# A change to a kernel

A Trainium2 kernel in raw Bass. Each change is traced through the code before it is run; then its result is given, and at the end why.

## The inputs

From the reference program:

~~~python
kernel_name = 'mk_vit_tower_cls_d2_tok_img768_r4_fc6875'
~~~

The reference program's inputs, by name, type and shape:

~~~text
x: float32 [8, 1, 256, 256]
cls_tok: float32 [1, 1, 192]
L0_tok_w: float32 [192, 1024]
L0_tok_b: float32 [192]
L0_attn_Wq: float32 [192, 192]
L0_attn_Wk: float32 [192, 192]
L0_attn_Wv: float32 [192, 192]
L0_attn_Wo: float32 [192, 192]
L0_ffn_w_fc: float32 [192, 6144]
L0_ffn_w_proj: float32 [6144, 192]
L0_ffn_w_gate: float32 [192, 8]
L1_attn_w_qkv: float32 [576, 192]
L1_attn_b_qkv: float32 [576]
L1_attn_w_proj: float32 [192, 192]
L1_attn_b_proj: float32 [192]
L1_ffn_router_w: float32 [16, 192]
L1_ffn_w1: float32 [192, 3072]
L1_ffn_w2: float32 [3072, 192]
~~~

## The kernel

This version passes the check below. Parts that the changes do not touch are left out, as marked.

~~~python
from contextlib import ExitStack
import concourse.bass as bass
from concourse import mybir
F32 = mybir.dt.float32
BF16 = mybir.dt.bfloat16
F32R = mybir.dt.float32r
I32 = mybir.dt.int32
ALU = mybir.AluOpType
ACT = mybir.ActivationFunctionType
X = mybir.AxisListType.X
XY = mybir.AxisListType.XY
B, D, PATCH = 8, 192, 64
S = PATCH + 1
KC, DC = 2, 96
DM = 2 * (D - 128)
NT = 5
HALF = 4 * S
NH, HD, HC = 12, 16, 6
TOKK = 8
EPS = 1e-5
HT = 128
MAGIC = 12582912.0
QMAX, SMIN = 255.0, 1e-8
# ... lines 24 to 29 left out
TWICE = 2 * 12
SLOT = 32
def build(nc, t):
    with ExitStack() as ctx:
        def sb(name, shape, dt=F32):
            return ctx.enter_context(nc.sbuf_tensor(name, shape, dt))
        def sem(name):
            return ctx.enter_context(nc.semaphore(name))
        PB = [ctx.enter_context(nc.psum_tensor(f"bank{i}", [128, 512], F32)) for i in range(8)]
        class Area:
            def __init__(self, name, words):
                self.raw, self.at, self.words = sb(name, [128, words]), 0, words
            def take(self, p, shape):
                n = 1
                for d in shape:
                    n *= d
                assert self.at + n <= self.words
                flat = self.raw[0:p, self.at:self.at + n]
                self.at += n
                names = "abcd"[:len(shape)]
                return flat.rearrange(f"p ({' '.join(names)}) -> p {' '.join(names)}", **dict(zip(names[1:], shape[1:])))
# ... lines 51 to 54 left out
        patches, w_tok = embed_in[:, :, 0:B * PATCH], embed_in[:, :, B * PATCH:]
        tok_bias = sb("tok_bias", [128, D])
        score_area = Area("score_area", ROWS * S)
        attn1_area = Area("attn1_area", 3 * KC * B * S + B * D + 2 * B * S + 8 * D)
        hidden_area = Area("hidden_area", ROWS * S)
        w_l0 = score_area.take(DC, [4, KC, D])
        w_gate0 = sb("w_gate0", [128, KC, E0])
        w_gate1 = sb("w_gate1", [128, KC, E1])
        ident = sb("ident", [128, 128])
# ... lines 64 to 67 left out
        xn = sb("xn", [128, NT, 128 + DM])
        xt = sb("xt", [128, KC, B * S])
        bn6 = sb("bn6", [128, NT, 6])
        mv = sb("mv", [128, NT, 2])
        var_eps = sb("var_eps", [128, NT])
        std = sb("std", [128, NT])
        rstd = sb("rstd", [128, NT])
        newton = sb("newton", [128, NT])
        shift = sb("shift", [128, NT])
# ... lines 77 to 84 stand in the diff
        rsum = sb("rsum", [128, NT])
        rinv = sb("rinv", [128, NT])
        left = sb("left", [128, NT, E1])
        comb0 = sb("comb0", [128, NT, E0])
        comb1 = sb("comb1", [128, NT, E1])
        raw_area = Area("raw_area", 2 * (KC * T0 * HT + T0 * D))
        fc_raw = raw_area.take(128, [2, KC, T0 * HT])
        pj_raw = raw_area.take(128, [2, T0, D])
# ... lines 93 to 110 left out
        row_pick = sb("row_pick", [128, E0 + E1])
        zeros = sb("zeros", [128, HALF], BF16)
        comb_dram = [nc.dram_tensor(f"comb{y}_dram", (n, B * S), F32).ap() for y, n in enumerate((E0, E1))]
        fold = sb("fold", [128, DM // 2])
        wq_raw = attn1_area.take(DC, [8, D])
        wq_amax = sb("wq_amax", [DC, 8])
        wq_scale = sb("wq_scale", [DC, 8])
        wq_inv = sb("wq_inv", [DC, 8])
        wq_int = score_area.take(DC, [8, D])
        w_qkv_t = sb("w_qkv_t", [DC, KC, 6 * DC], F32R)
        w_proj_t = sb("w_proj_t", [DC, KC, D], BF16)
        b_qkv = sb("b_qkv", [DC, 6])
        b_proj = sb("b_proj", [128, D])
        proj_scale = sb("proj_scale", [128, D])
# ... lines 125 to 168 left out
        def col(name, n=1):
# ... lines 170 to 172 left out
            at, w = columns[name]
            return c[:, at:at + w]
        def colp(name, p, i=0):
            at, _ = columns[name]
            return c[0:p, at + i:at + i + 1]
# ... lines 178 to 181 left out
        for name in ("exp_t", "exp_r", "exp_g", "exp_f", "s2", "s2_inv", "s2_z", "s2_lo", "s2_hi", "ratio"):
            col(name, 3)
        tok_in = [sem(f"tok_in{k}") for k in range(TOKK)]
# ... lines 185 to 190 stand in the diff
        raw_in = [sem(f"raw_in{s}") for s in range(2)]
        w_hi_done = [sem(f"w_hi_done{s}") for s in range(2)]
        w_lo_done = [sem(f"w_lo_done{s}") for s in range(2)]
        dve_done = sem("dve_done")
        act_done = sem("act_done")
        tok_mm = sem("tok_mm")
        ident_ready = sem("ident_ready")
        mv_ready = sem("mv_ready")
# ... lines 199 to 206 left out
        xt_dve = sem("xt_dve")
        pair_mm = sem("pair_mm")
# ... lines 209 to 221 stand in the diff
        gate_turn = sem("gate_turn")
        soft_in = sem("soft_in")
# ... lines 224 to 242 left out
        h_done = sem("h_done")
        wint_ready = sem("wint_ready")
        wint_t_mm = sem("wint_t_mm")
        wint_t_ready = sem("wint_t_ready")
# ... lines 247 to 300 left out
        def cls_cols(cols):
            return pairs(cols)[:, :, 0:2 * S:2 * S - 1]
        def patch_at(b):
            return 1 if b % 2 == 0 else 0
        def half(fm, kc, n):
            return fm[:, kc, 4 * n:4 * n + 4, :]
# ... lines 307 to 314 left out
        def rows(i):
            return 128 if i < 4 else B
        CHUNKS = [(0, 14), (14, 26), (26, 38), (38, 50)]
        TURN_BANKS = [(1, 2), (3, 0), (1, 2), (3, 0)]
# ... lines 319 to 321 left out
        SUMS = [2, 3, 4, 5]
# ... lines 323 to 330 left out
        LOAD_TILES = [T0] * E0 + [4] * 6
        LOADS = len(LOAD_TILES)
# ... lines 333 to 341 left out
        def entries_of(y, x):
            order = ENTRIES[y]
            at = order.index(("h", x))
            return order[at - 1:at + 1] if TILES[y][x].first and TILES[y][x].made else order[at:at + 1]
        def first_tile(y, turn):
            return next(x for x, tile in enumerate(TILES[y]) if tile.turn == turn)
# ... lines 348 to 350 left out
        def tiles_to(y, load):
            return sum(LOAD_TILES[E0 * y:load + 1])
        K_HEADS_ACT = (4, 5)
        block = ctx.enter_context(nc.Block())
        @block.sync
# ... lines 356 to 362 stand in the diff
            for s in range(2):
                load(s, t["fc0"][s], t["pj0"][s], T0)
            def comb_to_dram(y):
                sp.wait_ge(comb_t_ready, 2 * (y + 1))
                sp.dma_start(comb_dram[y], comb_t[0:(E0, E1)[y], :]).then_inc(comb_out, 16)
                sp.wait_ge(comb_out, 16 * (y + 1))
            def token_weights(y, turn):
                if turn >= 4:
                    sp.wait_ge(weighted[y], 2 * first_tile(y, turn - 3))
                row = TILES[y][first_tile(y, turn)].expert
                sp.dma_start(tok_w[turn % 4], comb_dram[y][row].partition_broadcast(128)).then_inc(tok_w_in[turn % 4], 16)
            def load0(n):
                sp.wait_ge(w_lo_done[n % 2], 4 * (n // 2))
                load(n % 2, t["fc0"][n], t["pj0"][n], T0)
            def load1(n):
                sp.wait_ge(w_lo_done[n % 2], 4 * ((E0 + n) // 2))
                if n == 1:
                    sp.wait_ge(pv_cls_mm, 1)
                    sp.wait_ge(e_ready, len(CHUNKS))
# ... lines 382 to 397 left out
            for b in range(B):
                lo = (b % 2) * PATCH
                if b % 4 == 0:
                    sp.wait_ge(h_done, 4 + b // 4)
                sp.dma_start(t["out"][b, 1:S, :], h[lo:lo + PATCH, b // 2, :]).then_inc(out_done, 16)
            sp.wait_ge(h_done, 6)
            sp.dma_start(t["out"][:, 0, :], h[0:B, 4, :]).then_inc(out_done, 16)
# ... lines 405 to 426 stand in the diff
                ones = v_pairs[64 * parity:64 * parity + 64, :, parity::2, :, HD:HD + 1]
                pool.memset(ones, 1.0).then_inc(v1_ones, 1)
            pool.wait_ge(sum_act, 2)
            pool.wait_ge(sum_dve, 2)
            pool.wait_ge(v1_ones, 2)
# ... lines 432 to 438 stand in the diff
                        pool.tensor_tensor(v_last[:, i, q::2, b, 0:HD], v_raw[:, 2 * i + b], own[:, q::2].broadcast_to([LR, HC, HD]),
                                           ALU.mult).then_inc(v_last_ready, 1)
                pool.tensor_scalar(v_last[:, i, :, :, HD], own.broadcast_to([LR, NH, 2]), 1.0, 0.0, ALU.mult,
# ... lines 442 to 444 left out
            pool.tensor_scalar(sc[:, a:z, :], sc[:, a:z, :], col("alpha"), MAGIC, ALU.mult, ALU.add).then_inc(last_t_ready, 1)
            for n, (a, z) in enumerate(CHUNKS[:-1]):
# ... lines 447 to 450 left out
        def _(pe):
            def wait_xt(r):
                pe.wait_ge(xt_act, 4 * (r + 1))
                pe.wait_ge(xt_dve, 2 * (r + 1))
            def transpose_x(r):
                for i in range(NT):
# ... lines 457 to 459 left out
                    for j in range(KC):
                        at = (i % 2) * 256 + j * 128 if i < 4 else j * B
# ... lines 462 to 465 left out
            def fill(n, bank=7):
                for _ in range(n):
                    pe.matmul(PB[bank][:, 0:HALF], zeros[:, 0:128], zeros[:], start=True, stop=True, skip_group_check=True)
# ... lines 469 to 471 left out
            def mm_kc(out, lhs, rhs):
                for kc in range(KC):
                    last = pe.matmul(out, lhs(kc), rhs(kc), start=(kc == 0), stop=(kc == KC - 1))
                return last
            def gate(r, w, n):
                wait_xt(r)
                pe.wait_ge(gates_in, 48)
                for m in range(2):
                    mm_kc(PB[3 + m][0:n, 0:HALF], lambda kc: w[0:(128, DM // 2)[kc], kc, 0:n],
                          lambda kc: xt[0:(128, DM // 2)[kc], kc, m * HALF:(m + 1) * HALF]).then_inc(gate_mm, 1)
# ... lines 482 to 487 left out
            def split3(out, lhs, rhs, start, stop):
                for n, (a, b) in enumerate(((0, 0), (0, 1), (1, 0))):
                    mm = pe.matmul(out, lhs[a], rhs[b], start=start and n == 0, stop=stop and n == 2,
                                   skip_group_check=True)
                return mm
            def comb_turn(layer, n_exp):
                pe.wait_ge(comb_ready, layer + 1)
                for i in range(NT):
                    n = rows(i)
                    out = PB[2][0:n_exp, i * 128:(i + 1) * 128] if i < 4 else PB[3][0:n_exp, 0:B]
                    last = pe.transpose(out, (comb0, comb1)[layer][0:n, i, :], ident[0:n, 0:n])
                last.then_inc(comb_mm, 1)
# ... lines 500 to 509 stand in the diff
                tiles = TILES[y]
                def entry(kind, x):
                    k = ENTRIES[y].index((kind, x))
                    if kind == "h" and tiles[x].j == 0:
                        pe.wait_ge(w_lo_done[tiles[x].slot], 4 * (tiles[x].load // 2) + 2)
                    for n in range(2):
                        if k >= 2:
                            pe.wait_ge(entry_out[y], 2 * k - 3 + n)
                        out, tok = PB[PAIRS[k % 2][n]][:, 0:HALF], slice(n * HALF, (n + 1) * HALF)
                        if kind == "w":
                            e = tiles[first_tile(y, x)].expert + (0, E0)[y]
                            mm = pe.matmul(out, row_pick[:, e:e + 1].broadcast_to([128, 128]), comb_t[:, tok],
                                           start=True, stop=True)
                        else:
# ... lines 524 to 526 left out
                            pe.matmul(out, fc_hi[:, s, 1, cols], x_mix[:, tok], start=False, stop=False,
                                      skip_group_check=True)
                            mm = pe.matmul(out, fc_lo[:, s, 1, cols], x_mix[:, tok], start=False,
                                           stop=True, skip_group_check=True)
                        mm.then_inc(entry_mm[y], 1)
                def project(x):
# ... lines 533 to 535 left out
                    for n in range(2):
# ... lines 537 to 540 left out
                        for part, hidden in enumerate((hid_hi, hid_lo)):
                            mm = pe.matmul(PB[SUMS[2 + n]][:, 0:HALF], pj_tails[:, s, j],
                                           hidden[:, x % 3, tok], start=x == 0 and part == 0, stop=part == 1,
                                           skip_group_check=True)
# ... lines 545 to 555 left out
            def turn_back(layer):
                for i in range(NT):
# ... lines 558 to 560 left out
                    out, at = PB[(0, 1, 6)[i // 2]][0:rows(i)], (i % 2) * D
                    pe.transpose(out[:, at:at + 128], tile_tokens(xt, 0, i), ident[:])
                    last = pe.matmul(out[:, at + 128:at + D], tile_tokens(xt, 1, i), fold[:], start=True, stop=True)
                    if i % 2 or i == 4:
                        last.then_inc(back_mm, 1)
            def statistics(r, stat, n, p):
                pe.wait_ge(stat_ready, r + 1)
                pe.transpose(PB[6][0:n, 0:p], stat, ident[0:p, 0:p]).then_inc(stat_t, 1)
# ... lines 569 to 590 stand in the diff
            for j in range(KC):
                for n in range(2):
                    mm_kc(PB[2 * j + n][0:DC, 0:HALF], lambda kc: w_qk[:, kc, j * DC:(j + 1) * DC],
# ... lines 594 to 633 stand in the diff
            for j in range(6):
                for n in range(2):
# ... lines 636 to 641 stand in the diff
                                           x[0:DC, kc, n * HALF:(n + 1) * HALF], start=kc + part == 0, stop=kc + part == 2)
                    mm.then_inc(qkv_mm, 1)
            statistics(0, stat_q[:].rearrange("p a j -> p (a j)"), 12, DC)
            def turn_v():
                own = [ident_bf[0:DC, 0:DC].rearrange("p (h q d) -> p h q d", q=2, d=HD)[:, :, q] for q in range(2)]
                pe.wait_ge(v_int_ready, 1)
                pe.wait_ge(ident_ready, 1)
                for n in range(2):
                    for what in range(3):
                        bank = PB[2 * what + n]
                        for b in range(4 * n, 4 * n + 4):
                            for kc in range(KC):
                                v = qkv_int[:, 4 + kc, b, :]
                                if what == 0:
                                    at = (b % 4) * D + kc * DC
                                    last = pe.transpose(bank[:, :].bitcast(BF16)[0:S, at:at + DC], v, ident_bf[0:DC, 0:DC])
                                elif what == 1:
                                    at = ((b % 4) * KC + kc) * (DC // 2)
                                    pe.matmul(bank[0:64, at:at + DC // 2], v[:, 1:S], own[0], start=True, stop=True)
                                    last = pe.matmul(bank[64:128, at:at + DC // 2], v[:, 0:S - 1], own[1], start=True, stop=True)
                                else:
                                    at = ((b % 4) * KC + kc) * (DC // 2)
# ... lines 664 to 669 left out
            for b in range(B):
                lo = SLOT * (b % 4)
# ... lines 672 to 676 left out
            for i in range(4):
                for kc in range(KC):
# ... lines 679 to 681 left out
                    bank = PB[2 + g % 6]
                    for b in (2 * i, 2 * i + 1):
                        lo = (b % 2) * PATCH
# ... lines 685 to 690 left out
            def turn_rows(c):
# ... lines 692 to 702 left out
                for g, bank in enumerate(TURN_BANKS[c]):
                    for k in ((0, 1, 2, 3), (4, 5))[g]:
                        at = (k % 4) * 128
# ... lines 706 to 723 left out
            def times_v_cls():
                for b in range(B):
                    for kc in range(KC):
                        at = (2 * b + kc) * TWICE
# ... lines 728 to 745 left out
            for i in range(4):
                for kc in range(KC):
                    at = (i % 2) * 256 + kc * 128
# ... lines 749 to 760 left out
            fill(46, 1)
            pe.wait_ge(mv_ready, 4)
            fill(14, 1)
            transpose_x(3)
            fill(4)
            gate(3, w_gate1, E1)
            wait_split_x(3)
            ffn(1, E1)
# ... lines 769 to 784 stand in the diff
                                   bias=shift[:, i:i + 1]).then_inc(xn_act, 1)
                    if r % 2:
                        act.activation(xn[:, i, D:], h[:, i, 128:D], ACT.Identity, scale=rstd[:, i:i + 1],
                                       bias=shift[:, i:i + 1]).then_inc(xn_act, 1)
                act.wait_ge(xt_mm, NT * r + 2)
                p = chunk_rows(r)
                for j in range(KC):
                    src = PB[0][0:p, :].rearrange("p (i j q) -> p i j q", i=2, j=2)[:, :, j]
                    act.activation(xt_patches(r, j, 0), src, ACT.Copy).then_inc(xt_act, 1)
                act.wait_ge(xt_mm, NT * r + 5)
                for j in range(KC):
                    to = (xt[:, j, 512:520].rearrange("p (i b) -> p i b", b=2) if r % 2
                          else cls_cols(xt[0:DC, j, :]))
                    act.activation(to, PB[2][0:p, j * B:(j + 1) * B].rearrange("p (i b) -> p i b", b=2),
                                   ACT.Copy).then_inc(xt_act, 1)
                if r:
                    act.wait_ge(xt_act, 4 * (r + 1))
                    act.wait_ge(xt_dve, 2 * (r + 1))
                    act.activation(xt_hi[0:p, 0, :], xt[0:p, 0, :], ACT.Copy).then_inc(xhi_ready, 1)
                    if r % 2:
                        k = DM // 2
                        act.activation(xt_hi[k:DM, 1, :], xt[k:DM, 1, :], ACT.Copy).then_inc(xhi_ready, 1)
                        act.activation(x_mix[0:k, :], xt[0:k, 1, :], ACT.Copy).then_inc(xhi_ready, 1)
                    else:
                        act.activation(xt_hi[0:p, 1, :], xt[0:p, 1, :], ACT.Copy).then_inc(xhi_ready, 1)
# ... lines 810 to 825 stand in the diff
                if piece < 2:
                    ins = act.activation(fc_hi[:, s, piece, 0:w * HT], fc_raw[:, s, piece, 0:w * HT], ACT.Copy)
                else:
                    ins = act.activation(pj_parts[:, s, 0:w, 0:D], pj_raw[:, s, 0:w, :], ACT.Copy)
                ins.then_inc(w_hi_done[s], 1)
            def ffn(y):
                tiles = TILES[y]
                def entry(kind, x):
                    k = ENTRIES[y].index((kind, x))
                    for n in range(2):
                        act.wait_ge(entry_mm[y], 2 * k + n + 1)
                        src, tok = PB[PAIRS[k % 2][n]][:, 0:HALF], slice(n * HALF, (n + 1) * HALF)
# ... lines 838 to 841 left out
                def hi_part(x):
                    for n in range(2):
                        act.wait_ge(weighted[y], 2 * x + n + 1)
                        tok = slice(n * HALF, (n + 1) * HALF)
# ... lines 846 to 852 stand in the diff
                entry("h", 0)
                comb_turned(y, (E0, E1)[y])
# ... lines 855 to 862 left out
            def comb_turned(layer, n_exp):
# ... lines 864 to 866 left out
                act.activation(comb_t[0:n_exp, 0:512], PB[2][0:n_exp, :], ACT.Copy).then_inc(comb_t_ready, 1)
                act.activation(comb_t[0:n_exp, 512:520], PB[3][0:n_exp, 0:B], ACT.Copy).then_inc(comb_t_ready, 1)
            def sums_out(layer):
                act.wait_ge(pj_mm[layer], len(TILES[layer]))
                for c in range(KC):
                    act.activation(xt[:, c, 0:HALF], PB[SUMS[2 * c]][:, 0:HALF], ACT.Copy).then_inc(sum_act, 1)
# ... lines 873 to 900 stand in the diff
                    g = 2 * j + n
                    act.wait_ge(qkv_mm, g + 1)
                    act.activation(half(qkv, j, n), PB[g % 8][0:DC, 0:HALF].rearrange("p (b s) -> p b s", s=S),
                                   ACT.Identity, scale=wq_scale[:, j:j + 1], bias=b_qkv[:, j:j + 1]).then_inc(qkv_ready, 1)
            v = qkv[:, 4:6]
            act.wait_ge(s1_ready, 1)
            act.activation(v, v, ACT.Copy, scale=colp("s1_inv", DC)).then_inc(v_act, 1)
            act.wait_ge(v_act, 1)
            act.activation(v, v, ACT.Copy, bias=MAGIC).then_inc(v_act, 1)
            act.wait_ge(v_dve, 1)
            act.wait_ge(s2_ready, 1)
            act.activation(v, v, ACT.Copy, scale=colp("ratio", DC, 2)).then_inc(v_act, 1)
# ... lines 913 to 957 left out
            def turned_rows(c, g):
                act.wait_ge(et_mm, 2 + 2 * c + g)
                bank, at = PB[TURN_BANKS[c][g]], HC * c + 4 * g
# ... lines 961 to 990 left out
            for g in range(2):
                act.wait_ge(o1t_mm, g + 1)
                src = PB[1 + g][:, :].bitcast(BF16)[0:DC, 0:512].rearrange("p (i j q) -> p i j q", i=2, j=2)
                for kc in range(KC):
                    last = act.activation(o1_t[:, kc, 256 * g:256 * (g + 1)].rearrange("p (i q) -> p i q", i=2),
                                          src[:, :, kc], ACT.Copy)
                    if kc == 0:
                        last.then_inc(act_done, 1)
                act.wait_ge(act_done, 3 + g)
# ... lines 1000 to 1005 left out
        def _(dve):
            steps = [0]
            def then(ins):
                steps[0] += 1
                ins.then_inc(dve_done, 1)
                dve.wait_ge(dve_done, steps[0])
            def settle(ins):
                steps[0] += 1
# ... lines 1014 to 1027 stand in the diff
                then(dve.reciprocal(rstd[:], std[:]))
                then(dve.scalar_tensor_tensor(newton[:], rstd[:], -0.5, rstd[:], ALU.mult, ALU.mult))
                then(dve.tensor_tensor(newton[:], newton[:], var_eps[:], ALU.mult))
                dve.scalar_tensor_tensor(rstd[:], newton[:], 1.5, rstd[:], ALU.add, ALU.mult).then_inc(rstd_ready, 1)
                dve.wait_ge(rstd_ready, r + 1)
                dve.scalar_tensor_tensor(shift[:], mv[:, :, 0], -1.0, rstd[:], ALU.mult, ALU.mult).then_inc(shift_ready, 1)
                for i in (0, 2, 4):
                    n = rows(i)
                    dve.tensor_scalar(xn[0:n, i, 0:D], h[0:n, i, :], mv[0:n, i, 0:1], rstd[0:n, i:i + 1],
                                      ALU.subtract, ALU.mult).then_inc(xn_dve, 1)
                    if r % 2:
                        dve.tensor_scalar(xn[0:n, i, D:], h[0:n, i, 128:D], mv[0:n, i, 0:1], rstd[0:n, i:i + 1],
                                          ALU.subtract, ALU.mult).then_inc(xn_dve, 1)
                dve.wait_ge(xt_mm, NT * r + 4)
                for j in range(KC):
                    src = PB[1][0:chunk_rows(r), :].rearrange("p (i j q) -> p i j q", i=2, j=2)[:, :, j]
                    dve.tensor_copy(xt_patches(r, j, 2), src).then_inc(xt_dve, 1)
# ... lines 1045 to 1077 left out
            def weights_lo(load, piece):
                s, w = load % 2, LOAD_TILES[load]
                dve.wait_ge(w_hi_done[s], 3 * (load // 2) + piece + 1)
                if piece < 2:
                    lo, raw, hi = (fc[:, s, piece, 0:w * HT] for fc in (fc_lo, fc_raw, fc_hi))
                    dve.tensor_tensor(lo, raw, hi.bitcast(F32), ALU.subtract).then_inc(w_lo_done[s], 1)
                else:
                    for part, cols in ((pj_head, slice(0, 128)), (pj_tail, slice(128, D))):
                        dve.tensor_tensor(part[1][:, s, 0:w], pj_raw[:, s, 0:w, cols], part[0][:, s, 0:w].bitcast(F32),
                                          ALU.subtract).then_inc(w_lo_done[s], 1)
            def ffn(y, n_exp):
                tiles = TILES[y]
                for x in range(len(tiles)):
# ... lines 1091 to 1095 left out
                    for n in range(2):
                        tok = slice(n * HALF, (n + 1) * HALF)
# ... lines 1098 to 1100 left out
                    for n in range(2):
                        tok = slice(n * HALF, (n + 1) * HALF)
                        dve.wait_ge(hid_hi_ready[y], 2 * x + n + 1)
# ... lines 1104 to 1113 stand in the diff
                    dve.tensor_copy(xt[:, c, HALF:2 * HALF], PB[SUMS[2 * c + 1]][:, 0:HALF]).then_inc(sum_dve, 1)
                for g in range(3):
                    dve.wait_ge(back_mm, 3 * layer + g + 1)
                    n, w = (128, 2) if g < 2 else (B, 1)
                    hh = h[0:n, 2 * g:2 * g + w, :]
                    dve.tensor_tensor(hh, hh, PB[(0, 1, 6)[g]][0:n, 0:w * D].rearrange("p (i d) -> p i d", d=D),
                                      ALU.add).then_inc(h_done, 1)
                    if layer == 0:
                        dve.wait_ge(h_done, g + 1)
                        for i in range(2 * g, 2 * g + w):
                            token_stats(2, i)
            def statistics(r, n, p):
                dve.wait_ge(stat_t, r + 1)
                dve.tensor_reduce(red[0:n, r:r + 1], PB[6][0:n, 0:p], X, ALU.max).then_inc(red_ready, 1)
# ... lines 1128 to 1154 left out
            settle(dve.memset(col("magic"), MAGIC))
            settle(dve.memset(col("magic_top"), MAGIC + QMAX))
# ... lines 1157 to 1160 left out
            for i, k in enumerate((-LN2, EXP_B / EXP_A, EXP_C / EXP_A)):
                settle(dve.memset(exp_k[:, i:i + 1], k))
            settle(dve.memset(stat_o[:], -3.0e38))
# ... lines 1164 to 1205 stand in the diff
                hh = h[0:n, 2 * g:2 * g + w, :]
                then(dve.scalar_tensor_tensor(hh, PB[(6, 7, 0)[g]][0:n, 0:w * D].rearrange("p (i d) -> p i d", d=D), 0.1, hh,
                                              ALU.mult, ALU.add))
                for i in range(2 * g, 2 * g + w):
                    token_stats(1, i)
# ... lines 1211 to 1217 stand in the diff
            for j in range(6):
                dve.wait_ge(qkv_ready, 2 * j + 2)
                settle(dve.tensor_reduce(stat_q[:, 0, j:j + 1], qkv[:, j], XY, ALU.max))
# ... lines 1221 to 1223 left out
            dve.wait_ge(dve_done, steps[0])
# ... lines 1225 to 1271 left out
            for kc in range(KC):
                q = cls_cols(qkv_int[:, kc].rearrange("p b s -> p (b s)")).unsqueeze(3).broadcast_to([DC, 4, 2, SLOT])
                own = cls_mask[:, kc, :].unsqueeze(1).unsqueeze(1).broadcast_to([DC, 4, 2, SLOT])
# ... lines 1275 to 1402 left out
            def output(i):
# ... lines 1404 to 1406 left out
                for b in range(2):
                    lo = PATCH * b
# ... lines 1409 to 1534 left out
~~~

## The check

Each version is built for the chip and then run in the instruction-level simulator with its race detector on. The run must end, and the outputs must be finite and agree with the reference within bounds. A version can fail by a data race, a semaphore race, a deadlock, NaN or inf, wrong values, a read of memory that it has not written, or a refusal by the build. The simulator fills memory that was never written with NaN and refuses most reads of bytes that still belong to an earlier tile.

## Change 1, to the kernel above

~~~diff
--- before.py
+++ after.py
@@ -77,8 +77,9 @@
         eps_c = sb("eps_c", [128, 1])
         z0 = attn1_area.take(DC, [KC, B, S])
         w_qk, w_vo = (attn1_area.take(DC, [KC, D]) for _ in range(2))
-        u0 = attn1_area.take(S, [B, D])
-        a0_cls = attn1_area.take(S, [B, B])
+        x_rows = attn1_area.take(S, [B, D])
+        o0 = attn1_area.take(DC, [KC, B, S])
+        o0_cls = attn1_area.take(DC, [KC, B])
         s0, a0 = (attn1_area.take(S, [B, S]) for _ in range(2))
         logits, below, probs = (sb(name, [128, NT, E1 + 8]) for name in ("logits", "below", "probs"))
         first_root = sb("first_root", [128, 1])
@@ -185,6 +186,7 @@
         bias_in = sem("bias_in")
         w_l0_in = sem("w_l0_in")
         consts_in = sem("consts_in")
+        ident_in = sem("ident_in")
         gates_in = sem("gates_in")
         wq_in = sem("wq_in")
         bq_in = sem("bq_in")
@@ -209,13 +211,13 @@
         z0_mm = sem("z0_mm")
         pair_ready = sem("pair_ready")
         z0_ready = sem("z0_ready")
-        a0_cls_zero = sem("a0_cls_zero")
-        u0_mm = sem("u0_mm")
-        u0_ready = sem("u0_ready")
+        x_rows_mm = sem("x_rows_mm")
+        x_rows_ready = sem("x_rows_ready")
         s0_mm = sem("s0_mm")
         s0_ready = sem("s0_ready")
         a0_ready = sem("a0_ready")
-        a0_cls_ready = sem("a0_cls_ready")
+        o0_mm = sem("o0_mm")
+        o0_ready = sem("o0_ready")
         y0_mm = sem("y0_mm")
         gate_mm = sem("gate_mm")
         gate_out = sem("gate_out")
@@ -356,7 +358,10 @@
         def _(sp):
             for k in range(TOKK):
                 sp.dma_start(embed_in[:, k, :], t["embed_in"][k]).then_inc(tok_in[k], 16)
+            sp.dma_start(tok_bias[:], t["tok_bias"].partition_broadcast(128)).then_inc(bias_in, 16)
+            sp.dma_start(h[0:B, 4, :], t["cls_tok"].partition_broadcast(B)).then_inc(bias_in, 16)
             sp.dma_start(w_l0[:], t["w_l0"]).then_inc(w_l0_in, 16)
+            sp.dma_start(ident[:], t["ident"]).then_inc(ident_in, 16)
             def load(s, fc, pj, w):
                 sp.dma_start(fc_raw[:, s, :, 0:w * HT], fc).then_inc(raw_in[s], 16)
                 sp.dma_start(pj_raw[:, s, 0:w, :], pj).then_inc(raw_in[s], 16)
@@ -405,22 +410,20 @@
             sp.wait_ge(out_done, 16 * (B + 1))
         @block.gpsimd
         def _(pool):
-            pool.dma_start(tok_bias[:], t["tok_bias"].partition_broadcast(128)).then_inc(bias_in, 16)
-            pool.dma_start(h[0:B, 4, :], t["cls_tok"].partition_broadcast(B)).then_inc(bias_in, 16)
-            pool.dma_start(ident[:], t["ident"]).then_inc(consts_in, 16)
+            pool.wait_ge(tok_in[TOKK - 1], 16)
+            pool.dma_start(row_pick[:], t["row_pick"]).then_inc(gates_in, 16)
+            pool.dma_start(w_gate0[:], t["w_gate0"]).then_inc(gates_in, 16)
+            pool.dma_start(w_gate1[:], t["w_gate1"]).then_inc(gates_in, 16)
+            pool.dma_start(wq_raw[:, 0:6, :], t["w_qkv"]).then_inc(wq_in, 16)
+            pool.dma_start(wq_raw[:, 6:8, :], t["w_proj"]).then_inc(wq_in, 16)
+            pool.dma_start(fold[:], t["fold"]).then_inc(consts_in, 16)
             pool.dma_start(head_mask[:], t["head_mask"]).then_inc(consts_in, 16)
             pool.dma_start(cls_mask[:], t["cls_mask"]).then_inc(consts_in, 16)
             pool.dma_start(last_mask[:], t["last_mask"]).then_inc(consts_in, 16)
-            pool.dma_start(fold[:], t["fold"]).then_inc(consts_in, 16)
-            pool.wait_ge(tok_in[TOKK - 1], 16)
-            pool.dma_start(wq_raw[:, 0:6, :], t["w_qkv"]).then_inc(wq_in, 16)
-            pool.dma_start(wq_raw[:, 6:8, :], t["w_proj"]).then_inc(wq_in, 16)
-            pool.dma_start(row_pick[:], t["row_pick"]).then_inc(gates_in, 16)
-            pool.dma_start(w_gate0[:], t["w_gate0"]).then_inc(gates_in, 16)
-            pool.dma_start(w_gate1[:], t["w_gate1"]).then_inc(gates_in, 16)
             pool.dma_start(b_qkv[:], t["b_qkv"]).then_inc(bq_in, 16)
             pool.dma_start(b_proj[:], t["b_proj"].partition_broadcast(128)).then_inc(bq_in, 16)
             pool.wait_ge(tok_mm, 4)
+            pool.wait_ge(xt_dve, 2)
             pool.memset(v_pairs[:], 0.0).then_inc(v_zero, 1)
             pool.wait_ge(v_zero, 1)
             for parity in range(2):
@@ -432,7 +435,7 @@
             pool.memset(e_last.bitcast(F32), 0.0).then_inc(e_last_zero, 1)
             pool.wait_ge(v_raw_ready, 2)
             own = last_mask[:].unsqueeze(2)
-            pool.wait_ge(consts_in, 80)
+            pool.wait_ge(consts_in, 64)
             for i in range(4):
                 for b in range(2):
                     for q in range(2):
@@ -500,10 +503,10 @@
             def turn_weights(hr):
                 for kc in range(KC):
                     for j in range(4):
-                        last = pe.transpose(PB[2 + 2 * hr + kc][0:DC, j * DC:(j + 1) * DC],
+                        last = pe.transpose(PB[3 + 2 * hr + kc][0:DC, j * DC:(j + 1) * DC],
                                             wq_int[:, 4 * hr + j, kc * DC:(kc + 1) * DC], ident[0:DC, 0:DC])
                     if hr:
-                        last = pe.matmul(PB[4 + kc][:, 4 * DC:5 * DC], wq_scale[:, 6 + kc:7 + kc].broadcast_to([DC, 128]),
+                        last = pe.matmul(PB[5 + kc][:, 4 * DC:5 * DC], wq_scale[:, 6 + kc:7 + kc].broadcast_to([DC, 128]),
                                          ident[0:DC, 0:DC], start=True, stop=True)
                     last.then_inc(wint_t_mm, 1)
             def ffn(y, n_exp):
@@ -569,22 +572,27 @@
                 pe.wait_ge(red_ready, r + 1)
                 pe.matmul(PB[7][:, 0:n], red[0:n, r:r + 1].broadcast_to([n, 128]), ident[0:n, 0:n],
                           start=True, stop=True).then_inc(stat_b, 1)
-            for k in range(TOKK):
+            def embed(k, i):
+                return pe.matmul(PB[i][:, 0:D], patches[:, k, i * 128:(i + 1) * 128], w_tok[:, k, :],
+                                 start=(k == 0), stop=(k == TOKK - 1), skip_group_check=True)
+            for k in range(TOKK - 2):
                 pe.wait_ge(tok_in[k], 16)
                 for i in range(4):
-                    mm = pe.matmul(PB[i][:, 0:D], patches[:, k, i * 128:(i + 1) * 128], w_tok[:, k, :],
-                                   start=(k == 0), stop=(k == TOKK - 1))
-                    if k == TOKK - 1:
-                        mm.then_inc(tok_mm, 1)
+                    embed(k, i)
+            pe.wait_ge(tok_in[TOKK - 2], 16)
+            pe.wait_ge(tok_in[TOKK - 1], 16)
+            for i in range(4):
+                embed(TOKK - 2, i)
+                embed(TOKK - 1, i).then_inc(tok_mm, 1)
             pe.wait_ge(zeros_ready, 1)
-            fill(12)
+            fill(4)
             pe.wait_ge(w_l0_in, 16)
             for n, (first, second) in enumerate(((0, 1), (2, 3))):
                 for j in range(KC):
                     mm_kc(PB[4 + n][0:DC, j * D:(j + 1) * D], lambda kc: w_l0[:, first, kc, j * DC:(j + 1) * DC],
                           lambda kc: w_l0[:, second, kc, :]).then_inc(pair_mm, 1)
-            fill(10)
-            pe.wait_ge(consts_in, 80)
+            fill(8)
+            pe.wait_ge(ident_in, 16)
             transpose_x(0)
             wait_xt(0)
             pe.wait_ge(pair_ready, 1)
@@ -594,40 +602,48 @@
                           lambda kc: xt_half(kc, n)).then_inc(z0_mm, 1)
             pe.wait_ge(pair_ready, 2)
             for b in range(B):
-                last = mm_kc(PB[4 + b // 2][0:S, (b % 2) * D:(b % 2 + 1) * D], lambda kc: xt[0:DC, kc, b * S:(b + 1) * S],
-                             lambda kc: w_vo[:, kc, :])
+                for kc in range(KC):
+                    at = (b % 2) * D + kc * DC
+                    last = pe.transpose(PB[4 + b // 2][0:S, at:at + DC], xt[0:DC, kc, b * S:(b + 1) * S],
+                                        ident[0:DC, 0:DC])
                 if b % 2:
-                    last.then_inc(u0_mm, 1)
+                    last.then_inc(x_rows_mm, 1)
             pe.wait_ge(z0_ready, 4)
             for b in range(B):
                 last = mm_kc(PB[b // 4][0:S, (b % 4) * S:(b % 4 + 1) * S], lambda kc: z0[:, kc, b, :],
                              lambda kc: xt[0:DC, kc, b * S:(b + 1) * S])
                 if b % 4 == 3:
                     last.then_inc(s0_mm, 1)
-            pe.wait_ge(wint_ready, 1)
-            turn_weights(0)
-            pe.wait_ge(u0_ready, 4)
-            for b in range(B):
-                pe.wait_ge(a0_ready, b // 4 + 1)
-                i, lo = b // 2, (b % 2) * PATCH
-                last = pe.matmul(PB[6 + i // 2][lo:lo + PATCH, (i % 2) * D:(i % 2 + 1) * D],
-                                 a0[:, b, patch_at(b):patch_at(b) + PATCH], u0[:, b, :], start=True, stop=True)
-                if b % 4 == 3:
+            for n in range(2):
+                pe.wait_ge(x_rows_ready, (2, 4)[n])
+                pe.wait_ge(a0_ready, n + 1)
+                for j in range(KC):
+                    bank = PB[(2, 4)[n] + j]
+                    for b in range(4 * n, 4 * n + 4):
+                        last = pe.matmul(bank[0:DC, (b % 4) * S:(b % 4 + 1) * S], x_rows[:, b, j * DC:(j + 1) * DC],
+                                         a0[:, b, :], start=True, stop=True)
+                    last.then_inc(o0_mm, 1)
+            o0_cols = o0.rearrange("p j b s -> p j (b s)")
+            for i in range(NT):
+                pe.wait_ge(o0_ready, (2, 2, 4, 4, 6)[i])
+                lhs = o0_cols[:, :, 2 * S * i + 1:2 * S * i + 129] if i < 4 else o0_cls
+                last = mm_kc(PB[(6, 7, 0)[i // 2]][0:rows(i), (i % 2) * D:(i % 2 + 1) * D],
+                             lambda kc: lhs[:, kc, :], lambda kc: w_vo[:, kc, :])
+                if i % 2 or i == 4:
                     last.then_inc(y0_mm, 1)
-            pe.wait_ge(a0_cls_ready, 2)
-            for b in range(B):
-                last = pe.matmul(PB[0][0:B, 0:D], a0_cls[:, b, :], u0[:, b, :], start=b == 0, stop=b == B - 1)
-            last.then_inc(y0_mm, 1)
-            turn_weights(1)
-            fill(20, 1)
-            pe.wait_ge(wint_t_ready, 6)
+            fill(34, 1)
             transpose_x(1)
             fill(4)
             gate(1, w_gate0, E0)
             wait_split_x(1)
             ffn(0, E0)
+            pe.wait_ge(consts_in, 64)
             turn_back(0)
-            fill(34)
+            pe.wait_ge(wint_ready, 1)
+            turn_weights(0)
+            pe.wait_ge(h_done, 3)
+            turn_weights(1)
+            fill(10)
             transpose_x(2)
             fill(16)
             wait_split_x(2)
@@ -636,6 +652,10 @@
                     g = 2 * j + n
                     if g >= 8:
                         pe.wait_ge(qkv_ready, g - 7)
+                    if g == 0:
+                        pe.wait_ge(wint_t_ready, 2)
+                    if g == 5:
+                        pe.wait_ge(wint_t_ready, 6)
                     for kc in range(KC):
                         for part, x in enumerate((xt_hi, xt_lo)):
                             mm = pe.matmul(PB[g % 8][0:DC, 0:HALF], w_qkv_t[:, kc, j * DC:(j + 1) * DC],
@@ -769,16 +789,17 @@
             turn_back(1)
         @block.scalar
         def _(act):
+            def pair_out(n, pair):
+                act.wait_ge(pair_mm, 2 * n + 2)
+                act.activation(pair[:], PB[4 + n][0:DC, 0:KC * D].rearrange("p (j d) -> p j d", d=D),
+                               ACT.Copy).then_inc(pair_ready, 1)
             def layernorm(r):
                 if r == 0:
                     act.wait_ge(eps_ready, 1)
                 act.wait_ge(mv_ready, r + 1)
                 act.activation(std[:], mv[:, :, 1], ACT.Sqrt, bias=eps_c[:]).then_inc(std_ready, 1)
                 if r == 0:
-                    for n, pair in enumerate((w_qk, w_vo)):
-                        act.wait_ge(pair_mm, 2 * n + 2)
-                        act.activation(pair[:], PB[4 + n][0:DC, 0:KC * D].rearrange("p (j d) -> p j d", d=D),
-                                       ACT.Copy).then_inc(pair_ready, 1)
+                    pair_out(0, w_qk)
                 act.wait_ge(shift_ready, r + 1)
                 for i in (1, 3):
                     act.activation(xn[:, i, 0:D], h[:, i, :], ACT.Identity, scale=rstd[:, i:i + 1],
@@ -810,16 +831,16 @@
             def softmax_exp(r, n):
                 act.wait_ge(soft_in, r + 1)
                 act.activation(probs[:, :, 0:n + 8], below[:, :, 0:n + 8], ACT.Exp).then_inc(soft_exp, 1)
-            def turned_weights():
+            def turned_weights(hr):
                 for kc in range(KC):
-                    act.wait_ge(wint_t_mm, kc + 1)
-                    act.activation(w_qkv_t[:, kc, 0:4 * DC], PB[2 + kc][0:DC, 0:4 * DC], ACT.Copy).then_inc(wint_t_ready, 1)
-                for kc in range(KC):
-                    act.wait_ge(wint_t_mm, kc + 3)
-                    act.activation(w_qkv_t[:, kc, 4 * DC:6 * DC], PB[4 + kc][0:DC, 0:2 * DC], ACT.Copy).then_inc(act_done, 1)
-                    act.activation(w_proj_t[:, kc, :], PB[4 + kc][0:DC, 2 * DC:4 * DC], ACT.Copy).then_inc(wint_t_ready, 1)
-                    act.activation(proj_scale[:, kc * DC:(kc + 1) * DC], PB[4 + kc][:, 4 * DC:5 * DC],
-                                   ACT.Copy).then_inc(wint_t_ready, 1)
+                    act.wait_ge(wint_t_mm, 2 * hr + kc + 1)
+                    if hr == 0:
+                        act.activation(w_qkv_t[:, kc, 0:4 * DC], PB[3 + kc][0:DC, 0:4 * DC], ACT.Copy).then_inc(wint_t_ready, 1)
+                    else:
+                        act.activation(w_qkv_t[:, kc, 4 * DC:6 * DC], PB[5 + kc][0:DC, 0:2 * DC], ACT.Copy).then_inc(act_done, 1)
+                        act.activation(w_proj_t[:, kc, :], PB[5 + kc][0:DC, 2 * DC:4 * DC], ACT.Copy).then_inc(wint_t_ready, 1)
+                        act.activation(proj_scale[:, kc * DC:(kc + 1) * DC], PB[5 + kc][:, 4 * DC:5 * DC],
+                                       ACT.Copy).then_inc(wint_t_ready, 1)
             def weights_hi(load, piece):
                 s, w = load % 2, LOAD_TILES[load]
                 act.wait_ge(raw_in[s], 32 * (load // 2 + 1))
@@ -846,7 +867,7 @@
                         act.activation(hid_hi[:, x % 3, tok], hid_w[:, x % 2, tok], ACT.Copy).then_inc(hid_hi_ready[y], 1)
                 def next_weights(x):
                     j, load = tiles[x].j, tiles[x].load
-                    if load and j <= 2 and load + 1 < LOADS:
+                    if j <= 2 and load + 1 < LOADS:
                         if j == 2 and load > E0 * y:
                             act.wait_ge(pj_mm[y], tiles_to(y, load - 1))
                         weights_hi(load + 1, j)
@@ -873,28 +894,34 @@
             act.wait_ge(eps_ready, 1)
             act.activation(first_root[:], eps_c[:], ACT.Sqrt)
             layernorm(0)
+            pair_out(1, w_vo)
             for j in range(KC):
                 for n in range(2):
                     act.wait_ge(z0_mm, 2 * j + n + 1)
                     act.activation(half(z0, j, n), PB[2 * j + n][0:DC, 0:HALF].rearrange("p (b s) -> p b s", s=S),
                                    ACT.Copy).then_inc(z0_ready, 1)
-            for first in range(2):
-                for piece in range(3):
-                    weights_hi(first, piece)
-            for g in range(4):
-                act.wait_ge(u0_mm, g + 1)
-                act.activation(u0[:, 2 * g:2 * g + 2, :], PB[4 + g][0:S, 0:2 * D].rearrange("p (b d) -> p b d", d=D),
-                               ACT.Copy).then_inc(u0_ready, 1)
+                    if 2 * j + n in (0, 1):
+                        weights_hi(0, n)
             for n in range(2):
                 act.wait_ge(s0_mm, n + 1)
                 act.activation(s0[:, 4 * n:4 * n + 4, :], PB[n][0:S, 0:HALF].rearrange("p (b s) -> p b s", s=S),
                                ACT.Copy, scale=0.001).then_inc(s0_ready, 1)
-            turned_weights()
+            for n in range(2):
+                act.wait_ge(o0_mm, 2 * n + 1)
+                act.activation(half(o0, 0, n), PB[(2, 4)[n]][0:DC, 0:HALF].rearrange("p (b s) -> p b s", s=S),
+                               ACT.Copy).then_inc(o0_ready, 1)
+            act.wait_ge(o0_ready, 4)
+            for j in range(KC):
+                act.activation(o0_cls[:, j, :].rearrange("p (i b) -> p i b", b=2),
+                               cls_cols(o0[:, j].rearrange("p b s -> p (b s)")), ACT.Copy).then_inc(o0_ready, 1)
+            weights_hi(0, 2)
             layernorm(1)
             softmax_exp(0, E0)
             ffn(0)
             sums_out(0)
+            turned_weights(0)
             layernorm(2)
+            turned_weights(1)
             act.wait_ge(bq_in, 32)
             for j in range(6):
                 for n in range(2):
@@ -1014,14 +1041,15 @@
                 ins.then_inc(dve_done, 1)
             def token_stats(r, i):
                 settle(dve.bn_stats(bn6[0:rows(i), i, :], h[0:rows(i), i, :]))
-            def layernorm(r):
+            def spread(i):
+                settle(dve.bn_aggr(mv[0:rows(i), i, :], bn6[0:rows(i), i, :]))
+            def layernorm(r, left_over=range(NT)):
                 dve.wait_ge(dve_done, steps[0])
-                for i in range(NT):
-                    last = dve.bn_aggr(mv[0:rows(i), i, :], bn6[0:rows(i), i, :])
-                    if i < NT - 1:
-                        settle(last)
+                for i in left_over[:-1]:
+                    spread(i)
+                i = left_over[-1]
                 dve.wait_ge(dve_done, steps[0])
-                last.then_inc(mv_ready, 1)
+                dve.bn_aggr(mv[0:rows(i), i, :], bn6[0:rows(i), i, :]).then_inc(mv_ready, 1)
                 dve.wait_ge(mv_ready, r + 1)
                 then(dve.tensor_scalar(var_eps[:], mv[:, :, 1], EPS, None, ALU.add))
                 dve.wait_ge(std_ready, r + 1)
@@ -1104,10 +1132,30 @@
                         dve.tensor_tensor(hid_lo[:, x % 3, tok], hid_w[:, x % 2, tok], hid_hi[:, x % 3, tok].bitcast(F32),
                                           ALU.subtract).then_inc(hid_lo_ready[y], 1)
                     j, load = tiles[x].j, tiles[x].load
-                    if load and j <= 2 and load + 1 < LOADS:
+                    if j <= 2 and load + 1 < LOADS:
                         if j == 2 and load > E0 * y:
                             dve.wait_ge(pj_mm[y], tiles_to(y, load - 1))
                         weights_lo(load + 1, j)
+                    if y == 0 and j >= 3 and load <= 2:
+                        whole_weights(3 * load + j - 3)
+            def whole_weights(piece):
+                if piece == 0:
+                    dve.wait_ge(wq_in, 32)
+                dve.wait_ge(dve_done, steps[0])
+                part = slice(4 * (piece % 2), 4 * (piece % 2) + 4)
+                if piece < 2:
+                    settle(dve.tensor_reduce(wq_amax[:, part], wq_raw[:, part], X, ALU.max, apply_absolute_value=True))
+                elif piece == 2:
+                    settle(dve.tensor_scalar(wq_scale[:], wq_amax[:], 1.0 / 127.0, SMIN, ALU.mult, ALU.max))
+                elif piece == 3:
+                    settle(dve.reciprocal(wq_inv[:], wq_scale[:]))
+                elif piece < 6:
+                    settle(dve.tensor_tensor(wq_int[:, part], wq_raw[:, part],
+                                             wq_inv[:, part].unsqueeze(2).broadcast_to([DC, 4, D]), ALU.mult))
+                elif piece == 6:
+                    settle(dve.tensor_scalar(wq_int[:], wq_int[:], MAGIC, MAGIC, ALU.add, ALU.subtract))
+                elif piece == 7:
+                    dve.tensor_scalar(wq_int[:], wq_int[:], -128.0, 127.0, ALU.max, ALU.min).then_inc(wint_ready, 1)
             def add_sums(layer):
                 dve.wait_ge(pj_mm[layer], len(TILES[layer]))
                 for c in range(KC):
@@ -1164,42 +1212,31 @@
             settle(dve.memset(stat_y[:], -3.0e38))
             dve.memset(eps_c[:], EPS).then_inc(eps_ready, 1)
             dve.wait_ge(bias_in, 32)
+            token_stats(0, 4)
             for i in range(4):
                 dve.wait_ge(tok_mm, i + 1)
                 settle(dve.tensor_tensor(h[:, i, :], PB[i][:, 0:D], tok_bias[:], ALU.add))
-                if i:
-                    dve.wait_ge(dve_done, steps[0] - 1)
-                    token_stats(0, i - 1)
-            token_stats(0, 4)
-            dve.wait_ge(dve_done, steps[0])
-            token_stats(0, 3)
-            layernorm(0)
-            dve.wait_ge(consts_in, 80)
+                dve.wait_ge(dve_done, steps[0] - 1)
+                spread(i - 1 if i else 4)
+                dve.wait_ge(dve_done, steps[0] - 1)
+                token_stats(0, i)
+            layernorm(0, (3,))
+            dve.wait_ge(ident_in, 16)
             dve.tensor_copy(ident_bf[:], ident[:]).then_inc(ident_ready, 1)
-            dve.wait_ge(dve_done, steps[0])
-            dve.wait_ge(wq_in, 32)
-            then(dve.tensor_reduce(wq_amax[:], wq_raw[:], X, ALU.max, apply_absolute_value=True))
-            then(dve.tensor_scalar(wq_scale[:], wq_amax[:], 1.0 / 127.0, SMIN, ALU.mult, ALU.max))
-            then(dve.reciprocal(wq_inv[:], wq_scale[:]))
-            then(dve.tensor_tensor(wq_int[:], wq_raw[:], wq_inv[:].unsqueeze(2).broadcast_to([DC, 8, D]), ALU.mult))
-            then(dve.tensor_scalar(wq_int[:], wq_int[:], MAGIC, MAGIC, ALU.add, ALU.subtract))
-            dve.tensor_scalar(wq_int[:], wq_int[:], -128.0, 127.0, ALU.max, ALU.min).then_inc(wint_ready, 1)
-            dve.memset(a0_cls[:], 0.0).then_inc(a0_cls_zero, 1)
             for piece in range(2):
                 weights_lo(0, piece)
+            for g in range(4):
+                dve.wait_ge(x_rows_mm, g + 1)
+                dve.tensor_copy(x_rows[:, 2 * g:2 * g + 2, :],
+                                PB[4 + g][0:S, 0:2 * D].rearrange("p (b d) -> p b d", d=D)).then_inc(x_rows_ready, 1)
             for n in range(2):
                 dve.wait_ge(s0_ready, n + 1)
                 s = s0[:, 4 * n:4 * n + 4, :]
                 dve.scalar_tensor_tensor(a0[:, 4 * n:4 * n + 4, :], s, 1.0, s, ALU.add, ALU.mult).then_inc(a0_ready, 1)
-            for piece in range(3):
-                weights_lo(1, piece)
-            dve.wait_ge(a0_cls_zero, 1)
             for n in range(2):
-                dve.wait_ge(a0_ready, n + 1)
-                own = a0_cls.rearrange("p b m -> p (b m)")[:, 4 * n * (B + 1):(4 * n + 3) * (B + 1) + 1:B + 1]
-                dve.tensor_copy(own.rearrange("p (i q) -> p i q", q=2),
-                                cls_cols(a0[:, 4 * n:4 * n + 4, :].rearrange("p b s -> p (b s)"))).then_inc(a0_cls_ready, 1)
-            weights_lo(0, 2)
+                dve.wait_ge(o0_mm, 2 * n + 2)
+                dve.tensor_copy(half(o0, 1, n), PB[(2, 4)[n] + 1][0:DC, 0:HALF].rearrange("p (b s) -> p b s", s=S)).then_inc(
+                    o0_ready, 1)
             for g in range(3):
                 dve.wait_ge(y0_mm, g + 1)
                 n, w = (128, 2) if g < 2 else (B, 1)
@@ -1211,7 +1248,9 @@
             layernorm(1)
             split_x(1, E0)
             route(0, E0, 2, comb0)
+            weights_lo(0, 2)
             ffn(0, E0)
+            dve.wait_ge(consts_in, 64)
             add_sums(0)
             layernorm(2)
             split_x(2)
~~~

### Trace

1. Hunks in order.
- Allocation: `u0`, `a0_cls` go; `x_rows`, `o0`, `o0_cls` are taken from `attn1_area`.
- Semaphores: `ident_in`, `x_rows_mm`, `x_rows_ready`, `o0_mm`, `o0_ready` come in; the `u0_*` and `a0_cls_*` ones go.
- SP: `tok_bias`, `cls_tok`, `ident` loads move here.
- Pool: DMAs reordered, new `xt_dve` wait, `consts_in` 80 becomes 64.
- `turn_weights`: banks 2..5 become 3..6.
- PE main: embed reordered, `x_rows` transposes, `o0` and y0 matmuls, `turn_weights` moved behind `turn_back(0)`, new waits at g == 0 and g == 5.
- ACT: `pair_out`, `turned_weights(hr)`, `o0` copies, weight pieces moved.
- DVE: `spread`, `layernorm(r, left_over)`, `whole_weights` inside `ffn`, `x_rows` and `o0` copies.

2. Space. `attn1_area` holds 3·1040 + 1536 + 1040 + 1536 = 7232 words. The printed takes are z0 1040, pairs 768, x_rows 1536, o0 1040, o0_cls 16, s0 and a0 1040, wq_raw 1536, which sum to 6976. That fits; further takes, if any, are in lines left out.

3. Constants. Four DMAs now feed `consts_in`, so 64 is the full count, and `ident_in` has one DMA. PE waits `ident_in` 16 before `transpose_x(0)`, DVE before `ident_bf`. `fold` is first read, in the printed lines, by `turn_back(0)`, behind `pe.wait_ge(consts_in, 64)`. `gates_in` 48 and `wq_in` 32 are still full counts. These close.

4. Embed. For k = 0..5 all four banks are visited, then k = 6 and 7 per bank, each bank opening with `start=(k == 0)`. Banks are separate, so no group clears another. `tok_mm` still rises once per bank in order i = 0..3, matching `dve.wait_ge(tok_mm, i + 1)`.

5. First statistics. With `token_stats(0, 4)` as step s, i = 0 adds into h at s+1, waits for s, runs `spread(4)` at s+2, waits for s+1, then takes stats of tile 0 at s+3. At i = 1, h is s+4, the wait is s+3 and `spread(0)` reads finished bn6. At the end `layernorm(0, (3,))` waits for all steps and aggregates tile 3. Five tiles are covered.

6. `x_rows`. The transposes write PB4..PB7 behind `pair_ready` 2, after ACT has read PB4 and PB5. Could ACT fail to reach `pair_out(1, w_vo)`? It comes after `layernorm(0)`, whose transposes PE issues before that wait. No cycle. DVE copies group g at `x_rows_mm` g+1, and only DVE raises `x_rows_ready`, in order.

7. `o0` banks. For n = 0 PE writes PB2 and PB3, freed by `z0_ready` 4; for n = 1 PB4 and PB5, freed by `x_rows_ready` 4. The operands sit on partitions 0..64, and the output is 96 by 260 words, inside one bank. `o0_mm` rises only on PE: 1 for (n0, j0), 2 for (n0, j1), 3 for (n1, j0), 4 for (n1, j1). ACT waits 1 and 3, DVE waits 2 and 4. Correct.

8. `o0_ready`. Who raises it? ACT does in `act.activation(half(o0, 0, n), ...)` for n = 0 and n = 1, and DVE does in `dve.tensor_copy(half(o0, 1, n), ...)` for n = 0 and n = 1. ACT then adds two more for `o0_cls`. PE waits `pe.wait_ge(o0_ready, (2, 2, 4, 4, 6)[i])`.
At i = 0 PE reads columns 1..128 of both kc, so it needs ACT n = 0 and DVE n = 0. The value 2 is also reached by ACT n = 0 plus ACT n = 1, or by both DVE copies.
Is ACT n = 1 held behind DVE n = 0? ACT n = 1 waits only `o0_mm` 3, which needs PE's n = 1 matmuls. Those wait `x_rows_ready` 4 and `a0_ready` 2, both raised by DVE before its first `o0` copy. So nothing puts DVE's n = 0 copy before ACT's n = 1 increment. In the other direction, DVE n = 1 waits `o0_mm` 4, which does not depend on ACT's first copy either.
The architecture page of the Trainium skill says the engines run in parallel and synchronise only through semaphores. The wait for 2 therefore can be met by different increments. Elsewhere the printed code gives such pairs a semaphore per engine: `xt_act` and `xt_dve`, `sum_act` and `sum_dve`.

9. Other waits on the same semaphore. ACT's `act.wait_ge(o0_ready, 4)` comes when only four increments exist, since its own last two follow it. PE's 4 is safe: ACT raises 5 and 6 only after seeing 4. PE's 6 is the total. Only the value 2 is ambiguous, at i = 0 and i = 1.

10. y0 banks. PB6 and PB7 are free at `x_rows_ready` 4. PB0 held s0, which ACT read before `a0_ready`. `fill(34, 1)` writes PB1, whose s0 half ACT has read before `a0_ready` 2. These close.

11. Weight pieces. Load 0 is made as hi pieces 0, 1, 2 on ACT and lo pieces 0, 1, 2 on DVE, and `ffn` now makes load 1 while load 0's tiles run. With load = 0, `load > E0 * y` is false, and slot 1 has had no earlier user. SP's two first loads precede its waits, so no cycle shows.

12. `whole_weights`. Pieces 0..7 are all reached when loads 0..2 each have j = 3, 4, 5; T0 and E0 are in lines left out. Each piece waits for every earlier DVE step, and piece 7 raises `wint_ready` once.

13. Moved turns. `turn_weights(0)` writes PB3 and PB4, `turn_weights(1)` PB5 and PB6 after `h_done` 3, which frees PB6 from `turn_back`. The waits that protect PB3..PB5 after the sums stand in lines left out of `turn_back`. The g == 0 wait of 2 frees PB3 and PB4, the g == 5 wait of 6 frees PB5 and PB6. `wint_t_ready` totals 2 + 4 = 6, all from ACT. ACT's `turned_weights(1)` follows `layernorm(2)`, and PE's turn does not wait for it.

14. Weighing. The finding is step 8: two engines raise `o0_ready`, and a partial count is used as though the two streams advanced in step. It holds on every schedule as a missing order. The early read of `o0` is its consequence, possible only on some timings. The forecast is that the detector reports the ambiguous wait on `o0_ready` as a semaphore race, with a data race on `o0` as the second possibility.

Verdict before the run: it fails with a semaphore race (chance of passing: 8 in 100).

### Result

The version failed with a semaphore race.

~~~text
SemaphoreRace: Activation (I-2851) increments semaphore 145:o0_ready from 2 to 3 and is not ordered after PE (I-362)'s wait for it >= 2, which can be met by DVE (I-3828) (incremented it to 2) and also by this update: on hardware the wait may pass after either.
~~~

## Trying a fix

Step 8 found it: PE (I-362) waits for `o0_ready` 2 at i = 0; DVE (I-3828) can supply that count, and so can Activation (I-2851), whose update takes 2 to 3. A repair needs one counter per engine, at every printed wait on it.

~~~diff
--- before.py
+++ after.py
@@ -218,5 +218,6 @@
         a0_ready = sem("a0_ready")
         o0_mm = sem("o0_mm")
-        o0_ready = sem("o0_ready")
+        o0_act = sem("o0_act")
+        o0_dve = sem("o0_dve")
         y0_mm = sem("y0_mm")
         gate_mm = sem("gate_mm")
@@ -626,5 +627,6 @@
             o0_cols = o0.rearrange("p j b s -> p j (b s)")
             for i in range(NT):
-                pe.wait_ge(o0_ready, (2, 2, 4, 4, 6)[i])
+                pe.wait_ge(o0_act, (1, 1, 2, 2, 4)[i])
+                pe.wait_ge(o0_dve, (1, 1, 2, 2, 2)[i])
                 lhs = o0_cols[:, :, 2 * S * i + 1:2 * S * i + 129] if i < 4 else o0_cls
                 last = mm_kc(PB[(6, 7, 0)[i // 2]][0:rows(i), (i % 2) * D:(i % 2 + 1) * D],
@@ -910,9 +912,10 @@
                 act.wait_ge(o0_mm, 2 * n + 1)
                 act.activation(half(o0, 0, n), PB[(2, 4)[n]][0:DC, 0:HALF].rearrange("p (b s) -> p b s", s=S),
-                               ACT.Copy).then_inc(o0_ready, 1)
-            act.wait_ge(o0_ready, 4)
+                               ACT.Copy).then_inc(o0_act, 1)
+            act.wait_ge(o0_act, 2)
+            act.wait_ge(o0_dve, 2)
             for j in range(KC):
                 act.activation(o0_cls[:, j, :].rearrange("p (i b) -> p i b", b=2),
-                               cls_cols(o0[:, j].rearrange("p b s -> p (b s)")), ACT.Copy).then_inc(o0_ready, 1)
+                               cls_cols(o0[:, j].rearrange("p b s -> p (b s)")), ACT.Copy).then_inc(o0_act, 1)
             weights_hi(0, 2)
             layernorm(1)
@@ -1237,5 +1240,5 @@
                 dve.wait_ge(o0_mm, 2 * n + 2)
                 dve.tensor_copy(half(o0, 1, n), PB[(2, 4)[n] + 1][0:DC, 0:HALF].rearrange("p (b s) -> p b s", s=S)).then_inc(
-                    o0_ready, 1)
+                    o0_dve, 1)
             for g in range(3):
                 dve.wait_ge(y0_mm, g + 1)
~~~

`o0_act` rises 1, 2 for the halves and 3, 4 for `o0_cls`; `o0_dve` rises 1, 2. Each has one raising engine, so later increments follow the counted ones, and each PE wait names both copies it reads. No wait asks for more than before, so no cycle is added. The cost is one more semaphore. The main risk is a second fault behind the first, such as a bank reuse in the moved weight turns or in left-out lines. Chance of passing: 82 in 100.

The patched version passed the check.

The run confirms that nothing else in change 1 fails this check; the patched version was not run on a chip. The patch cures the fault and gives up one semaphore, no part of the change. "No wait asks for more than before" is false: 2 could be met without DVE, and `o0_dve` 1 cannot. DVE's copy waits only `o0_mm` 2, raised earlier on PE, so no cycle follows. "A repair needs one counter per engine" is too strict: by the rule below, a PE wait for 4 at i = 0 and i = 1 would also be unambiguous, since ACT raises 5 and 6 only after seeing 4, but it would hold the first tiles for the n = 1 copies. That repair was not run. The message does not say "at i = 0"; i = 1 also waits for 2.

## Why change 1 failed

For a wait for at least a count, an increment that the wait did not count is safe when it is ordered after the wait, or after the increments that were counted. ACT's second copy is ordered after neither when DVE supplies the 2.

Before the change PE waited on `u0_ready`, raised by ACT alone, and on `a0_ready` and `a0_cls_ready`, raised by DVE alone, so each value had one meaning.

A chip would be open to harm: the Trainium skill's architecture page says engines synchronise only through semaphores, so PE could read the kc = 1 half of `o0` before DVE wrote it. That early read was not run.

The trace in hindsight. Steps 8 and 9 decided it, and they hold: step 8 showed that ACT n = 1 is held by nothing that follows DVE's n = 0 copy, and step 9 narrowed the ambiguity to the value 2.

The data race on `o0` named as second in step 14 is the same missing order. The patched version does not have it, since PE waits for each engine's own copy. Its pass also settles, for this check, the doubts resting on left-out lines: further `attn1_area` takes (step 2), unprinted readers of `fold` (step 3), T0 and E0 (step 12) and the protection of PB3..PB5 (step 13).

To carry over. When a change lets two engines raise one semaphore, list for each partial wait value every set of increments that can reach it. If the engines are not ordered against each other, a count that needs all the increments possible by then is unambiguous.
